# A change to a kernel

A Trainium2 kernel in raw Bass. Each change is traced through the code before it is run; then its result is given, and at the end why.

## The inputs

From the reference program:

~~~python
kernel_name = 'mk_gnn_preln_d2_gnn_r64_57b8d2'
~~~

The reference program's inputs, by name, type and shape:

~~~text
x: float32 [100000, 64]
src: int32 [25000]
dst: int32 [25000]
edge_attr_32: float32 [25000, 32]
L0_gnn_W_conv: float32 [64, 64]
L0_gnn_b_conv: float32 [64]
L0_gnn_W_res: float32 [64, 64]
L0_gnn_b_res: float32 [64]
L0_gnn_gamma: float32 [64]
L0_gnn_beta: float32 [64]
L1_gnn_W_m1: float32 [160, 80]
L1_gnn_b_m1: float32 [80]
L1_gnn_W_m2: float32 [80, 64]
L1_gnn_b_m2: float32 [64]
L1_gnn_W_c1: float32 [128, 96]
L1_gnn_b_c1: float32 [96]
L1_gnn_W_c2: float32 [96, 64]
L1_gnn_b_c2: float32 [64]
~~~

## The kernel

This version passes the check below. Parts that the changes do not touch are left out, as marked.

~~~python
from contextlib import ExitStack
import concourse.bass as bass
from concourse import mybir
F32 = mybir.dt.float32
BF16 = mybir.dt.bfloat16
I32 = mybir.dt.int32
ALU = mybir.AluOpType
ACT = mybir.ActivationFunctionType
AX = mybir.AxisListType.X
P = 128
D = 64
DE = 32
EJ = 4
EW = EJ * D
ER = 2 * EJ
EC = ER * D
EG = P * EJ
R = 16
RD = R * D
K = RD // P
STEP = P * R
HALF = 512
# ... lines 23 to 33 left out
XB = 8
STASH = 9
class Stage:
    def __init__(self, sem, incs=1):
        self.sem, self.incs = sem, incs
    def after(self, step, k=None):
        return step * self.incs + (self.incs if k is None else k)
    def part(self, eng, step, k):
        if step >= 0:
            eng.wait_ge(self.sem, step * self.incs + k)
    def done(self, eng, step):
        self.part(eng, step, self.incs)
class Slots:
    def __init__(self, sems, incs=16):
        self.sems, self.incs = sems, incs
    def of(self, step):
        return self.sems[step % len(self.sems)]
    def after(self, step):
        return (step // len(self.sems) + 1) * self.incs
    def done(self, eng, step):
        if step >= 0:
            eng.wait_ge(self.of(step), self.after(step))
# ... lines 56 to 58 left out
def program(nc, t, out):
# ... lines 60 to 62 left out
    NS = N // STEP
# ... lines 64 to 67 left out
    S = NS + 1
    G = NG + 1
    PAIRS = NS // 2 + 1
    H1, H2 = 80, 96
    with ExitStack() as ctx:
        def sb(name, shape, dt=F32):
            return ctx.enter_context(nc.sbuf_tensor(name, shape, dt))
        def pb(name):
            return ctx.enter_context(nc.psum_tensor(name, [P, 2 * HALF], F32))
        def sem(name):
            return ctx.enter_context(nc.semaphore(name))
        def stage(name, incs=1):
            return Stage(sem(name), incs)
# ... lines 81 to 83 left out
        r_rows = nc.dram_tensor("r_rows", (S, P, RD), F32).ap()
        edge_x = nc.dram_tensor("edge_x", (G, P, EC), F32).ap()
        edge_r = nc.dram_tensor("edge_r", (G, P, EC), F32).ap()
        edge_agg = nc.dram_tensor("edge_agg", (G, P, EW), F32).ap()
        prev_row = nc.dram_tensor("prev_row", (E,), F32).ap()
        next_row = nc.dram_tensor("next_row", (E,), F32).ap()
        ident = sb("ident", [P, P])
        fold = sb("fold", [P, D])
# ... lines 92 to 101 stand in the diff
        for name, n in PACKED:
            at[name] = packed[:, c0:c0 + n]
            c0 += n
        wres2, wc1_node, wc1, wm2 = at["wres2"], at["wc1_node"], at["wc1"], at["wm2"][0:H1, :]
        wconv = at["wconv"][0:D + 1, :]
        wc2 = at["wc2"][0:H2, :]
# ... lines 108 to 114 stand in the diff
        src_idx, dst_idx = edge_idx[:, 0, :], edge_idx[:, 1, :]
        put_first = sb("put_first", [P, G * EJ], I32)
# ... lines 117 to 124 left out
        cT = [sb(f"cT{b}", [H2, 2, HALF]) for b in range(2)]
# ... lines 126 to 134 left out
        rsum = sb("rsum", [P, 2 * S])
        rsq = sb("rsq", [P, S])
        stat = sb("stat", [P, 6, 2 * R + 2 * ER])
        flat = gout[1]
        prev_idx = zero[:, 0:G * EJ].bitcast(I32)
# ... lines 140 to 148 stand in the diff
        esq = [esq_wide[:, q * EC:(q + 1) * EC] for q in range(2)]
        rr = [sb(f"rr{q}", [P, EC]) for q in range(6)]
        prod = sb("prod", [P, EW])
# ... lines 152 to 154 left out
        heT = [sb(f"heT{q}", [P, EG]) for q in range(2)]
        inv = [sb(f"inv{q}", [P, EJ]) for q in range(2)]
        ragg = [sb(f"ragg{q}", [P, EW]) for q in range(2)]
# ... lines 158 to 160 left out
        ga = [weighted[q][:, :, :].rearrange("p j d -> p (j d)")[:, 0:EW] for q in range(2)]
# ... lines 162 to 165 left out
        x2e = [t_[:, :] for t_ in rr[4:6]] + [hT[:, q * EG:(q + 1) * EG] for q in range(2)]
        h2e = [t_[:, q * EG:(q + 1) * EG] for t_ in xt[1:4] for q in range(2)]
        dst_x2 = [t_[:, q * EG:(q + 1) * EG] for t_ in xt[4:6] for q in range(2)]
# ... lines 169 to 177 left out
        bnw = heT[0][:, :].rearrange("p (i d) -> p i d", d=D)
        W = [pb(f"banks{i}") for i in range(4)]
        def bank(i):
            return W[i // 2][:, (i % 2) * HALF:(i % 2 + 1) * HALF]
        bank_sum = bank(3)
        s_w = sem("weights_loaded")
        s_idx = sem("edge_idx_loaded")
        s_near = sem("dst_neighbours_loaded")
        s_same = sem("same_rows_stored")
# ... lines 187 to 193 stand in the diff
        s_bnp = sem("bn_summed")
        A_x = slots("x_loaded", XS)
# ... lines 196 to 204 left out
        A_relu = stage("r_ready", 2)
# ... lines 206 to 223 left out
        E_tc = stage("edge_hT_copied")
        E_r = stage("edge_r_product")
# ... lines 226 to 231 stand in the diff
        G_p = slots("agg_scattered", 4, 16 * EJ)
        G_a = slots("edge_agg_gathered", RS, 16 * EJ)
# ... lines 234 to 251 left out
        B_fin = stage("final_row_ready", 2)
        B_st = slots("final_rows_stored", 4)
# ... lines 254 to 261 stand in the diff
        C_sc = stage("filled_and_summed", 2)
        C_x = stage("edge_x2_summed", 2)
        C_cen = stage("edge_x2_centered")
        C_sq = stage("edge_x2_squared")
        C_ss = stage("edge_x2_squares_summed")
        C_h = stage("edge_h2_ready")
        C_t = stage("edge_h2_transposed")
# ... lines 269 to 289 left out
        def edges_of(g):
            return P if g < NG else PT
        def pair_shape(k):
            return (P, EG) if 2 * k + 1 < G else (D, edges_of(2 * k) * EJ)
        def group_of(n):
            return G - 1 - n
# ... lines 296 to 299 left out
        def is_group(g):
            return 0 <= g < G
        def blocks(a, p):
            return a if p == P else a.rearrange("f (k n) -> f k n", n=P)[:, :, 0:p]
        def rows(a):
            return a.rearrange("p (r d) -> p r d", d=D)
        def side(a, k):
            return a.rearrange("p (j s d) -> p j s d", s=2, d=D)[:, :, k, :]
        def per_row(a, n=D):
            return a.unsqueeze(2).broadcast_to([a.shape[0], a.shape[1], n])
        def cols(a, w):
# ... lines 311 to 316 stand in the diff
        @block.sync
        def _(sp):
            def load_x(s):
                A_ctr.done(sp, s - XS)
                p = nodes_of(s)
                sp.dma_start(xt[s % XS][0:p, :], dense_rows(x, s)).then_inc(A_x.of(s), 16)
# ... lines 323 to 325 left out
            sp.dma_start(packed[:, :], t["weights"]).then_inc(s_w, 16)
# ... lines 327 to 334 left out
            def store_r(s):
                sp.wait_ge(A_relu.sem, A_relu.after(s))
# ... lines 337 to 340 left out
                sp.dma_start(o, i).then_inc(A_st.of(s), 16)
# ... lines 342 to 346 left out
            def stash_x(n0, n1):
                for n in range(n0, n1):
                    g = group_of(n)
                    p = edges_of(g)
                    sp.wait_ge(G_x.of(n), G_x.after(n))
                    sp.dma_start(edge_x[g][0:p, :], x_ring[n % RS][0:p, :]).then_inc(X_st.of(n), 16)
# ... lines 353 to 366 left out
            def load_edge_x(n):
                E_ctr.done(sp, n - 4)
                sp.wait_ge(X_st.of(n), X_st.after(n))
                g = group_of(n)
                p = edges_of(g)
                sp.dma_start(xe[n % 4][0:p, :], edge_x[g][0:p, :]).then_inc(E_x.of(n), 16)
            def load_same(to, a, g, k, p0, p1, loaded):
                c = edges_of(g) * EJ
                sp.dma_start(to[p0:p1, 0:c], a[g * EG:g * EG + c].unsqueeze(0).broadcast_to([p1 - p0, c]))\
                  .then_inc(loaded.of(k), 16)
            def load_next(n):
                E_scan.done(sp, n - 2)
                load_same(same[n % 2], next_row, group_of(n), n, 0, D + 1, E_sm)
# ... lines 380 to 387 stand in the diff
            sp.wait_ge(s_same, 32)
            for n in range(4):
                load_edge_x(n)
            store_r(S - 1)
# ... lines 392 to 406 left out
            def load_rows(s):
                if s < XS:
                    sp.wait_ge(A_ctr.sem, A_ctr.after(S - 1))
# ... lines 410 to 414 left out
                sp.dma_start(blocks(x2T[s % XB][:, :], p), blocks(xT[s], p)).then_inc(B_x.of(s), 16)
            def load_r(s):
                if s == 0:
                    sp.wait_ge(A_rsq.sem, A_rsq.after(S - 1))
                    A_st.all_done(sp, S)
                    sp.wait_ge(s_zero, 16 * S)
                B_x2.done(sp, s - 4)
                p = nodes_of(s)
                sp.dma_start(blocks(rn[s % 4][:, :], p), blocks(r_rows[s], p)).then_inc(B_r.of(s), 16)
            def store_final(s):
                B_fin.done(sp, s)
                p = nodes_of(s)
# ... lines 427 to 439 stand in the diff
                c = edges_of(g) * EJ
                q = (g % 4) * DE
                sp.dma_start(attr[q:q + DE, 0:c], eaT[:, g * EG:g * EG + c]).then_inc(C_ea.of(g), 16)
            def load_prev(n):
# ... lines 444 to 446 left out
                elif n < MS:
                    sp.wait_ge(B_x2.sem, B_x2.after(S - 3))
                load_same(mask[n % MS], prev_row, min(n, G - 1), n, 0, D, C_sm)
                load_same(mask[n % MS], prev_row, max(n - LAG, 0), n, D, P, C_sm)
            def stash_agg(g0, g1):
                for g in range(g0, g1):
                    p = edges_of(g)
                    sp.wait_ge(G_a.of(g), G_a.after(g))
                    sp.dma_start(edge_agg[g][0:p, :], agg_ring[g % RS][0:p, :]).then_inc(Y_st.of(g), 16)
# ... lines 456 to 499 left out
            B_st.all_done(sp, S)
            C_put.all_done(sp, G)
        @block.gpsimd
        def _(pool):
            A = nc.gpsimd
# ... lines 505 to 511 stand in the diff
            limit = pool.to_reg(N - 1)
# ... lines 513 to 515 left out
            def gather(to, table, idx, signal):
                A.indirect_dma_start(to, None, table[:, :], bass.IndirectOffsetOnAxis(ap=idx, axis=0),
                                     bounds_check=limit, oob_is_err=False).then_inc(signal, 16)
            def scatter(table, idx, rows_of, signal):
                A.indirect_dma_start(table[:, :], bass.IndirectOffsetOnAxis(ap=idx, axis=0), rows_of, None,
# ... lines 521 to 556 left out
            pool.wait_ge(s_zero, 16 * S)
# ... lines 558 to 566 left out
        def _(dve):
            V = nc.vector
            def inverse_sqrt(total, tmp, n_mean, eps, done, midway=None):
# ... lines 570 to 577 left out
                done(V.scalar_tensor_tensor(out=a, in0=y, scalar=64.0 / 9, in1=y, op0=ALU.mult, op1=ALU.mult))
                done(V.tensor_tensor(a, a, v, ALU.mult))
                done(V.scalar_tensor_tensor(out=a, in0=a, scalar=-10.0 / 3, in1=a, op0=ALU.add, op1=ALU.mult))
                done(V.scalar_tensor_tensor(out=y, in0=a, scalar=5.0, in1=y, op0=ALU.add, op1=ALU.mult))
            def in_stage(st, step):
                k = [0]
                def done(ins):
                    k[0] += 1
# ... lines 586 to 592 stand in the diff
                V.memset(less_mean[h * D:(h + 1) * D, (1 - h) * D:(2 - h) * D], 0.0)
            for q, value in enumerate((LN_EPS, 4.0 * LN_EPS)):
# ... lines 595 to 615 stand in the diff
                for k in range(2):
                    V.tensor_tensor(flat[0:FP, (3 + k) * FC:(4 + k) * FC], flat[0:FP, k * FC:(k + 1) * FC].bitcast(I32),
# ... lines 618 to 622 left out
                V.tensor_scalar(first[:, :], same_prev, -1.0, 1.0, ALU.mult, ALU.add).then_inc(s_v, 1)
                V.scalar_tensor_tensor(out=put_first[:, :], in0=same_prev, scalar=float(BEYOND), in1=dst_idx,
                                       op0=ALU.mult, op1=ALU.add).then_inc(s_put, 1)
                V.scalar_tensor_tensor(out=put_last[:, :], in0=same_next, scalar=float(BEYOND), in1=dst_idx,
                                       op0=ALU.mult, op1=ALU.add).then_inc(s_put, 1)
# ... lines 628 to 630 left out
            def sum_squares(total, squares, squared, step, st):
                squared.done(dve, step)
                V.tensor_reduce(total, rows(squares), AX, ALU.add).then_inc(st.sem, 1)
# ... lines 634 to 637 left out
            def polish(k, p, c0, c1):
# ... lines 639 to 645 left out
                V.tensor_tensor(a, a, v, ALU.mult).then_inc(A_inv.sem, 1)
# ... lines 647 to 696 left out
            def edge_score(n):
# ... lines 698 to 702 left out
                V.tensor_tensor(rows(prod[0:p, :]), side(t_, 0), side(t_, 1), ALU.mult).then_inc(E_sc.sem, 1)
                dve.wait_ge(E_sc.sem, E_sc.after(n, 1))
                E_exp.done(dve, n - 2)
                V.tensor_reduce(score[n % 2][0:p, :], rows(prod[0:p, :]), AX, ALU.add).then_inc(E_sc.sem, 1)
# ... lines 707 to 712 left out
            def edge_scan(n):
                c = edges_of(group_of(n)) * EJ
                dve.wait_ge(E_wt.sem, E_wt.after(n))
                dve.wait_ge(E_sm.of(n), E_sm.after(n))
# ... lines 717 to 719 left out
                V.tensor_tensor_scan(sums[n % 2][:, 0:c][:, ::-1], same[n % 2][0:D + 1, 0:c][:, ::-1],
                                     bank(4 + n % 2)[0:D + 1, 0:c][:, ::-1], carry,
                                     ALU.mult, ALU.add).then_inc(E_scan.sem, 1)
            def edge_finish(n):
# ... lines 724 to 728 left out
                here = rows(agg_of(g, p))
                V.reciprocal(i_, acc[:, :, D]).then_inc(E_f.sem, 1)
                dve.wait_ge(E_f.sem, E_f.after(n, 1))
                V.tensor_tensor(i_, i_, first[0:p, g * EJ:(g + 1) * EJ], ALU.mult).then_inc(E_f.sem, 1)
                dve.wait_ge(E_f.sem, E_f.after(n, 2))
                V.tensor_tensor(here, acc[:, :, 0:D], per_row(i_), ALU.mult).then_inc(E_f.sem, 1)
            def edge_agg_r(n):
# ... lines 736 to 745 stand in the diff
                    if is_group(n):
                        edge_center(n)
                    if is_group(n - 2):
                        edge_weight(n - 2)
                for n in (a, b):
                    if is_group(n - 4):
                        edge_finish(n - 4)
                    if is_group(n):
                        p = edges_of(group_of(n))
# ... lines 755 to 766 left out
            def link(ins):
                c[0] += 1
                ins.then_inc(s_bnd, 1)
                dve.wait_ge(s_bnd, c[0])
            dve.wait_ge(A_relu.sem, A_relu.after(S - 1))
            dve.wait_ge(A_rsq.sem, A_rsq.after(S - 1))
# ... lines 773 to 796 left out
            def add_r(s):
                p = nodes_of(s)
                here = blocks(x2T[s % XB][:, :], p)
# ... lines 800 to 817 left out
            def add_out(u):
                s, p, c = half_of(u)
                here = blocks(x2T[s % XB][:, c], p)
                dve.wait_ge(B_og.sem, u + 1)
                V.tensor_tensor(here, here, blocks(gout[s % 2][:, c], p), ALU.add).then_inc(B_g.sem, 1)
            def final_half(u):
                s, p, c = half_of(u)
                here = h2[s % 4][0:p, c]
                dve.wait_ge(B_bt.sem, u + 1)
                V.tensor_tensor(here, bank(6)[0:p, :], here, ALU.add).then_inc(B_fin.sem, 1)
# ... lines 828 to 840 left out
            for i in range(PAIRS + 1):
# ... lines 842 to 852 left out
                    sum_x2(b + 2)
                invert_pair(i + 1, lambda: each((final_half, u - 1)))
# ... lines 855 to 863 stand in the diff
                r_ = slice(0 if low else D, P if high else D)
                c_ = EG if low and high else edges_of(n if low else g) * EJ
                if low:
                    dve.wait_ge(C_ft.sem, C_ft.after(n))
                    C_x.done(dve, n - 2)
# ... lines 869 to 871 left out
                dve.wait_ge(C_sm.of(n), C_sm.after(n))
                C_sc.done(dve, n - 1)
                V.tensor_tensor_scan(scanned[n % 2][r_, 0:c_], mask[n % MS][r_, 0:c_], bank(0)[r_, 0:c_],
                                     carry[1 - n % 2][r_, :], ALU.mult, ALU.add).then_inc(C_sc.sem, 1)
                dve.wait_ge(C_sc.sem, C_sc.after(n, 1))
                V.tensor_copy(carry[n % 2][r_, :], scanned[n % 2][r_, c_ - 1:c_]).then_inc(C_sc.sem, 1)
            def sum_x2(g):
                p = edges_of(g)
                c_ = p * EJ
                here = x2e[g % 4][:, 0:c_]
                dve.wait_ge(C_r.sem, C_r.after(g))
                dve.wait_ge(C_xt.sem, C_xt.after(g))
                V.tensor_tensor(here, here, bank(1)[:, 0:c_], ALU.add).then_inc(C_x.sem, 1)
                dve.wait_ge(C_x.sem, C_x.after(g, 1))
                dve.wait_ge(C_sc.sem, C_sc.after(g, 1))
                here = x2e[g % 4][0:D, 0:c_]
                V.scalar_tensor_tensor(out=here, in0=scanned[g % 2][0:D, 0:c_], scalar=bn2[0:D, 0:1], in1=here,
                                       op0=ALU.mult, op1=ALU.add).then_inc(C_x.sem, 1)
# ... lines 890 to 893 left out
            def pair_sum(k):
                w, c_ = pair_shape(k)
                here = outT[k % 2][0:w, 0:c_]
                dve.wait_ge(C_og.sem, C_og.after(k))
                V.tensor_tensor(here, here, dst_x2[k % 4][0:w, 0:c_], ALU.add).then_inc(C_g.sem, 1)
# ... lines 899 to 906 left out
            for i in range(-3, PAIRS + 2):
# ... lines 908 to 918 left out
                if is_group(a + 2):
# ... lines 920 to 933 stand in the diff
        @block.scalar
        def _(act):
            A = nc.scalar
            act.wait_ge(s_w, 16)
            def square(s, ready, summed, st):
# ... lines 939 to 941 left out
                A.activation(sq[s % 2][0:p, :], xc4[s % 4][0:p, :], ACT.Square).then_inc(st.sem, 1)
            def seed_roots(k, p, c0, c1, last_step):
                total, v, root = (stat[0:p, q, c0:c1] for q in (1, 2, 3))
                A_ss.done(act, last_step)
                A.activation(root, total, ACT.Sqrt, bias=root_bias[0:p, 1:2], scale=4.0 / D).then_inc(A_seed.sem, 1)
                A.activation(v, total, ACT.Identity, bias=root_bias[0:p, 0:1], scale=1.0 / D).then_inc(A_seed.sem, 1)
            def copy_hT(s):
                p = nodes_of(s)
                for b in range(2):
# ... lines 951 to 953 left out
                    A.activation(blocks(hT2[s % 2][:, c], p), blocks(W[0][:, c], p), ACT.Copy).then_inc(A_ht.sem, 1)
            def relu_r(s):
# ... lines 956 to 958 left out
                for b in range(2):
                    c = slice(b * HALF, (b + 1) * HALF)
                    act.wait_ge(A_r.sem, A_r.after(s, b + 1))
                    A.activation(blocks(rT[s % 2][:, c], p), blocks(W[1][:, c], p), ACT.Relu, bias=bres2[:, :],
                                 accum_out=rsum[:, 2 * s + b:2 * s + b + 1]).then_inc(A_relu.sem, 1)
            def square_r(s):
                p = nodes_of(s)
                act.wait_ge(A_relu.sem, A_relu.after(s))
# ... lines 967 to 989 left out
            def edge_square(n, p, ready, summed, st):
                ready.done(act, n)
                summed.done(act, n - 2)
                A.activation(esq[n % 2][0:p, :], ec[n % 4][0:p, :], ACT.Square).then_inc(st.sem, 1)
            def edge_exp(n):
# ... lines 995 to 997 left out
                A.activation(weighted[n % 2][0:p, :, D], score[n % 2][0:p, :], ACT.Exp, bias=shift[0:p, :])\
                 .then_inc(E_exp.sem, 1)
            def copy_heT(n):
                p = edges_of(group_of(n))
                act.wait_ge(E_t.sem, E_t.after(n))
                E_r.done(act, n - 2)
                A.activation(blocks(heT[n % 2][:, :], p), blocks(bank(6), p), ACT.Copy).then_inc(E_tc.sem, 1)
            def relu_edges(n):
# ... lines 1006 to 1013 stand in the diff
                act.wait_ge(E_f.sem, E_f.after(n))
                E_stat.done(act, n - 2)
                A.activation(aggsq[n % 2][0:p, :], agg_of(g, p), ACT.Square).then_inc(E_asq.sem, 1)
            def square_group(n):
                if is_group(n):
                    edge_square(n, edges_of(group_of(n)), E_ctr, E_ss, E_sq)
# ... lines 1020 to 1037 left out
            def norm_r(s):
                p = nodes_of(s)
                here = blocks(rn[s % 4][:, :], p)
                act.wait_ge(B_r.of(s), B_r.after(s))
                A.activation(here, here, ACT.Identity, bias=bn2[:, 1:2], scale=bn2[:, 0:1]).then_inc(B_rb.sem, 1)
# ... lines 1043 to 1053 left out
            def gelu_c(u):
# ... lines 1055 to 1057 left out
                to = cT[u % 2]
# ... lines 1059 to 1075 left out
            for u in range(2 * S + 2):
# ... lines 1077 to 1090 left out
                    norm_r(s + 5)
                if u % 4 == 3 and is_step(s + 6):
# ... lines 1093 to 1105 stand in the diff
                C_cen.done(act, g)
                C_ss.done(act, g - 2)
                if g == 0:
                    B_st.done(act, S - 4)
                A.activation(esq[g % 2][0:p, :], bank(3 + g % 2)[0:p, :], ACT.Square).then_inc(C_sq.sem, 1)
            def keep_dst(g):
                p = edges_of(g)
                h = (g % 2) * D
                act.wait_ge(C_x.sem, C_x.after(g))
                C_g.done(act, g // 2 - 4)
                if g == 0:
                    act.wait_ge(B_bt.sem, B_bt.after(S - 1))
                A.activation(dst_x2[(g // 2) % 4][h:h + D, 0:p * EJ], x2e[g % 4][0:D, 0:p * EJ], ACT.Copy)
            def copy_edge(g):
                c = edges_of(g) * EJ
                act.wait_ge(C_t.sem, C_t.after(g))
                C_m1.done(act, g - 4)
                if g == 0:
                    act.wait_ge(B_ss.sem, B_ss.after(S - 1))
                A.activation(pairT[g % 4][:, 0:c], bank(5)[:, 0:c], ACT.Copy).then_inc(C_tc.sem, 1)
            def edge_gelu1(g):
# ... lines 1127 to 1129 left out
                A.activation(m1T[g % 2][0:H1, 0:c], bank(2)[0:H1, 0:c], ACT.Gelu, bias=bm1[:, :]).then_inc(C_g1.sem, 1)
            def edge_gelu2(g):
                c = edges_of(g) * EJ
                act.wait_ge(C_m2.sem, C_m2.after(g))
                here = bank(0)[D:P, 0:c]
                A.activation(here, here, ACT.Gelu, bias=bm2[D:P, :]).then_inc(C_g2.sem, 1)
            def place_dst(g):
                c = edges_of(g) * EJ
                act.wait_ge(C_sc.sem, C_sc.after(g + LAG))
                if is_group(g + LAG):
                    act.wait_ge(C_x.sem, C_x.after(g + LAG))
                A.activation(scanned[g % 2][0:D, 0:c], pairT[g % 4][0:D, 0:c], ACT.Copy).then_inc(C_z.sem, 1)
            def edge_gelu_c(g):
# ... lines 1143 to 1145 left out
                if g == 0:
                    act.wait_ge(B_x2.sem, B_x2.after(S - 1))
# ... lines 1148 to 1155 left out
            for i in range(-2, PAIRS + 2):
# ... lines 1157 to 1163 left out
                for do, g in ((copy_edge, b), (edge_gelu2, q), (place_dst, p), (keep_dst, a + 2), (square_edges, a + 2),
                              (edge_gelu_c, p), (norm_edges, b + 4), (place_dst, q), (square_edges, b + 2),
                              (keep_dst, b + 2), (edge_gelu1, a), (edge_gelu_c, q)):
                    if is_group(g):
                        do(g)
        @block.tensor
        def _(pe):
# ... lines 1171 to 1178 stand in the diff
                    c = (4 * b + i) * P
                    ins = T.transpose(to[:, c:c + p], xc4[s % 4][0:p, c:c + P], ident[0:p, 0:p])
                ins.then_inc(st.sem, 1)
            def r_product(s, b):
# ... lines 1183 to 1185 left out
                A_relu.part(pe, s - 1, b + 1)
                T.matmul(blocks(W[1][:, c], p), wres2[:, :], blocks(hT2[s % 2][:, c], p), start=True, stop=True)\
                 .then_inc(A_r.sem, 1)
            for i in range(PAIRS):
                pair = [s for s in (2 * i, 2 * i + 1) if is_step(s)]
                for s in pair:
                    pe.wait_ge(A_h.sem, A_h.after(s))
                    for b in range(2):
                        A_ht.part(pe, s - 1, b + 1)
                        transpose_h(s, b, W[0], A_t)
# ... lines 1196 to 1202 stand in the diff
                E_scan.done(pe, n - 2)
                for j in range(EJ):
                    ins = T.transpose(bank(4 + n % 2)[0:D + 1, j * p:(j + 1) * p], weighted[n % 2][0:p, j, :],
                                      ident[0:p, 0:p])
                ins.then_inc(E_wt.sem, 1)
            def conv_product(n):
                p = edges_of(group_of(n))
                pe.wait_ge(E_scan.sem, E_scan.after(n))
                E_f.part(pe, n - 2, 3)
                if n < 2:
                    pe.wait_ge(A_ht.sem, A_ht.after(S - 1))
                for j in range(EJ):
                    ins = T.matmul(bank(n % 2)[0:p, j * (D + 1):(j + 1) * (D + 1)], sums[n % 2][:, j * p:(j + 1) * p],
                                   wconv[:, :], start=(j == 0), stop=(j == EJ - 1))
                ins.then_inc(E_acc.sem, 1)
            def transpose_edges(n):
                p = edges_of(group_of(n))
                pe.wait_ge(E_h.sem, E_h.after(n))
                E_tc.done(pe, n - 1)
                for j in range(EJ):
                    ins = T.transpose(bank(6)[:, j * P:j * P + p], ec[n % 4][0:p, j * P:(j + 1) * P], ident[0:p, 0:p])
                ins.then_inc(E_t.sem, 1)
            def edge_r_product(n):
# ... lines 1226 to 1235 stand in the diff
                pe.wait_ge(E_f.sem, E_f.after(n))
                pe.wait_ge(E_ra.sem, E_ra.after(n))
                if n == 0:
                    pe.wait_ge(A_relu.sem, A_relu.after(S - 1))
                T.matmul(bank_sum[:, 0:EW], ones[0:p, :], agg_of(g, p), start=(n == 0), stop=False)
                T.matmul(bank_sum[:, EW:2 * EW], twos[0:p, :], ragg[n % 2][0:p, :], start=False, stop=False)
                pe.wait_ge(E_asq.sem, E_asq.after(n))
                T.matmul(bank_sum[:, EW:2 * EW], ones[0:p, :], aggsq[n % 2][0:p, :], start=False, stop=(n == G - 1))\
# ... lines 1244 to 1249 stand in the diff
                if is_group(a):
                    transpose_edges(a)
# ... lines 1252 to 1265 left out
            T.matmul(bank(4)[:, 0:P], ones[:, :], bnz[:, :, :].rearrange("p a d -> p (a d)"),
                     start=True, stop=True).then_inc(s_bnp, 1)
            def center_x2(u):
                s, b = u // 2, u % 2
                p = nodes_of(s)
# ... lines 1271 to 1277 stand in the diff
                    ins = T.matmul(W[s % 2][0:p, c:c + P], x2T[s % XB][:, c:c + p], less_mean[:, :],
                                   start=(i == 0), stop=(i == 3))
                ins.then_inc(B_cen.sem, 1)
            def transpose_h2(u):
# ... lines 1282 to 1284 left out
                B_fin.part(pe, (u - 4) // 2, u % 2 + 1)
                if u == 0:
                    pe.wait_ge(s_bnd, BN_DONE)
                for i in range(4):
                    c = (4 * b + i) * P
                    ins = T.transpose(bank(6)[:, i * P:i * P + p], h2[s % 4][0:p, c:c + P], ident[0:p, 0:p])
                ins.then_inc(B_t.sem, 1)
            def c_product(u):
# ... lines 1293 to 1297 left out
                for i in range(2):
                    ins = T.matmul(blocks(bank(4 + i)[0:H2, :], p), wc1_node[i * D:i * D + D, :],
                                   blocks(hT[i * D:i * D + D, c], p), start=True, stop=True)
                ins.then_inc(B_c.sem, 1)
            def out_product(u):
# ... lines 1303 to 1306 left out
                for i in range(2):
                    ins = T.matmul(blocks(bank(7)[i * D:i * D + D, :], p), wc2[:, :], blocks(cT[u % 2][:, i, :], p),
                                   start=True, stop=True)
                ins.then_inc(B_o.sem, 1)
            def transpose_back(u):
# ... lines 1312 to 1318 left out
                for i in range(4):
                    c = (4 * b + i) * P
                    ins = T.transpose(bank(6)[0:p, i * P:(i + 1) * P], x2T[s % XB][:, c:c + p], ident[:, :])
                ins.then_inc(B_bt.sem, 1)
# ... lines 1323 to 1336 left out
                    c_product(u)
            def edge_blocks(to, source, p):
# ... lines 1339 to 1355 stand in the diff
                C_sc.part(pe, n - 1, 1)
                for j in range(EJ):
                    ins = T.transpose(bank(0)[0:D, j * p:(j + 1) * p], agg_of(n, p)[:, j * D:(j + 1) * D], ident[0:p, 0:p])
                ins.then_inc(C_ft.sem, 1)
            def center_edges(g):
                p = edges_of(g)
                to = bank(3 + g % 2)
                pe.wait_ge(C_x.sem, C_x.after(g))
                C_h.done(pe, g - 2)
                if g == 1:
                    pe.wait_ge(B_cg.sem, B_cg.after(S - 1))
                for j in range(EJ):
                    ins = T.matmul(to[0:p, j * P:(j + 1) * P], x2e[g % 4][:, j * p:(j + 1) * p], less_mean[:, :],
                                   start=(j == 0), stop=(j == EJ - 1))
                ins.then_inc(C_cen.sem, 1)
            def transpose_pair(g):
# ... lines 1372 to 1374 left out
                for j in range(EJ):
                    ins = T.transpose(bank(5)[:, j * p:(j + 1) * p], h2e[g % 6][0:p, j * P:(j + 1) * P], ident[0:p, 0:p])
                ins.then_inc(C_t.sem, 1)
            def message1(g):
                c = edges_of(g) * EJ
                k = (g % 4) * DE
                pe.wait_ge(C_ea.of(g), C_ea.after(g))
# ... lines 1382 to 1386 left out
            def message2(g):
# ... lines 1388 to 1392 left out
            def edge_c(g):
# ... lines 1394 to 1396 left out
                if g == 0:
                    pe.wait_ge(B_fin.sem, B_fin.after(S - 1))
                T.matmul(bank(6)[0:H2, 0:c], wc1[:, :], scanned[g % 2][:, 0:c], start=True, stop=True)\
                 .then_inc(C_c.sem, 1)
            def pair_out(k):
                C_fin.done(pe, 2 * k - 1)
                if k == 0:
                    pe.wait_ge(B_og.sem, B_og.after(S - 1))
                for g in range(2 * k, min(2 * k + 2, G)):
# ... lines 1406 to 1408 left out
                    ins = T.matmul(bank(7)[h:h + D, 0:c], wc2[:, :], ecT[g % 2][0:H2, 0:c], start=True, stop=True)
                ins.then_inc(C_o.sem, 1)
            def pair_back(k):
# ... lines 1412 to 1414 left out
                for j in range(EJ):
                    ins = T.transpose(bank(7)[0:p, j * P:j * P + w], outT[k % 2][0:w, j * p:(j + 1) * p], ident[0:w, 0:w])
                ins.then_inc(C_bt.sem, 1)
# ... lines 1418 to 1425 stand in the diff
                    pair_out(i - 2)
                for do, g in ((transpose_pair, b), (message2, q), (transpose_agg, b + 2), (transpose_x, b + 2),
                              (center_edges, a + 2)):
                    if is_group(g):
# ... lines 1430 to 1436 stand in the diff
FC = 200
# ... lines 1438 to 1445 stand in the diff
    for h in (slice(0, D), slice(D, P)):
        out["wres2"][h, h] = a["L0_gnn_W_res"]
        out["wc1_node"][h, :] = a["L1_gnn_W_c1"][0:D]
        out["bres2"][h, 0] = a["L0_gnn_b_res"]
        out["bc2"][h, 0] = a["L1_gnn_b_c2"]
# ... lines 1451 to 1458 left out
    for q in range(0, P, DE):
        out["wm1_edge"][q:q + DE, :] = a["L1_gnn_W_m1"][2 * D:2 * D + DE]
    out["bm1"][0:80, 0] = a["L1_gnn_b_m1"]
    out["bm2"][D:P, 0] = a["L1_gnn_b_m2"]
# ... lines 1463 to 1471 stand in the diff
    steps = -(-len(x) // STEP)
    pad = np.zeros((steps * STEP, D), np.float32)
    pad[:len(x)] = x
    pad = pad.reshape(steps, P, K, 2, D).transpose(0, 3, 4, 2, 1)
    return pad.reshape(steps, P, RD)
def edge_layout(src, dst):
    import numpy as np
    E = len(src)
    G = -(-E // EG)
# ... lines 1481 to 1512 left out
~~~

## The check

Each version is built for the chip and then run in the instruction-level simulator with its race detector on. The run must end, and the outputs must be finite and agree with the reference within bounds. A version can fail by a data race, a semaphore race, a deadlock, NaN or inf, wrong values, a read of memory that it has not written, or a refusal by the build. The simulator fills memory that was never written with NaN and refuses most reads of bytes that still belong to an earlier tile.

## Change 1, to the kernel above

~~~diff
--- before.py
+++ after.py
@@ -92,10 +92,8 @@
         less_mean = sb("less_mean", [P, P])
         ones = sb("ones", [P, P])
         twos = sb("twos", [P, P])
-        ones16 = sb("ones16", [D + 1, P], BF16)
         shift = sb("shift", [P, 1])
         root_bias = sb("root_bias", [P, 2])
-        bias16 = sb("bias16", [D + 1, 2, K, D], BF16)
         packed = sb("packed", [P, t["weights"].shape[1]])
         at = {}
         c0 = 0
@@ -108,7 +106,6 @@
         wm1, wm1_edge = at["wm1"], at["wm1_edge"]
         bres2, bm1, bm2, bc1, bc2 = at["bres2"], at["bm1"][0:H1, :], at["bm2"], at["bc1"][0:H2, :], at["bc2"]
         bn_in = at["bn_in"].rearrange("p (k d) -> p k d", k=2)
-        bias_in = at["bias_in"][0:D + 1, :].rearrange("p (k d) -> p k d", k=2)
         bn = sb("bn", [P, 2, D])
         bn2 = sb("bn2", [P, 2])
         edge_idx = sb("edge_idx", [P, 2, G * EJ], I32)
@@ -140,9 +137,6 @@
         next_idx = zero[:, G * EJ:2 * G * EJ].bitcast(I32)
         same_prev = zero[:, 2 * G * EJ:3 * G * EJ]
         same_next = zero[:, 3 * G * EJ:4 * G * EJ]
-        spare = cT[0][:, :, :].rearrange("p a n -> p (a n)")
-        bias_rest = spare[0:D + 1, 0:4 * D].rearrange("p (i b d) -> p i b d", i=2, b=2)
-        bias_part = spare[0:D + 1, 4 * D:7 * D].bitcast(BF16).rearrange("p (i b d) -> p i b d", i=3, b=2)
         agg = sb("agg", [P, G * EW])
         xe = [sb(f"xe{q}", [P, EC]) for q in range(4)]
         ec = [ec_wide[q // 2][:, (q % 2) * EC:(q % 2 + 1) * EC] for q in range(4)]
@@ -187,7 +181,6 @@
         s_c = sem("pool_constants")
         s_m = sem("vector_constants")
         s_v = sem("vector_setup")
-        s_b = sem("vector_bias_parts")
         s_put = sem("put_indices_ready")
         s_zero = sem("agg_rows_zeroed")
         s_bnd = sem("bn_vector")
@@ -226,6 +219,7 @@
         E_relu = stage("edge_r_ready")
         E_st = slots("edge_r_stored", 6)
         E_f = stage("agg_ready", 3)
+        E_rd = stage("dst_r_transposed")
         E_ra = stage("agg_times_r")
         E_asq = stage("agg_squared")
         E_stat = stage("edge_stats_added")
@@ -254,8 +248,7 @@
         C_ld = slots("edge_rows_loaded", 4, 48)
         C_ea = slots("edge_attr_loaded", 4)
         C_sm = slots("same_prev_loaded", MS, 32)
-        C_ga = stage("edge_agg_added")
-        C_rt = stage("edge_r_transposed")
+        C_ga = stage("edge_agg_added", 2)
         C_r = stage("edge_r_normed")
         C_xt = stage("edge_x_transposed")
         C_ft = stage("agg_transposed")
@@ -311,6 +304,10 @@
             return a.unsqueeze(1).broadcast_to([a.shape[0], w, a.shape[1]])
         def agg_of(g, p):
             return agg[0:p, g * EW:(g + 1) * EW]
+        def r_dst(n, p):
+            return bank(2)[0:p, (n % 2) * EW:(n % 2 + 1) * EW]
+        def packed_blocks(a, p):
+            return a if p == P else a[:, 0:p * EJ].rearrange("f (k n) -> f k n", n=p)
         def idx_of(a, g, j, p):
             return a[0:p, g * EJ + j:g * EJ + j + 1]
         block = ctx.enter_context(nc.Block())
@@ -380,8 +377,8 @@
             def store_edge_r(n):
                 sp.wait_ge(E_relu.sem, E_relu.after(n))
                 g = group_of(n)
-                p = edges_of(g)
-                sp.dma_start(edge_r[g][0:p, :], rr[n % 6][0:p, :]).then_inc(E_st.of(n), 16)
+                c = edges_of(g) * EJ
+                sp.dma_start(edge_r[g][:, 0:c], rr[n % 6][:, 0:c]).then_inc(E_st.of(n), 16)
             def zero_rows(s):
                 p = nodes_of(s)
                 sp.dma_start(dense_rows(agg_rows, s), zero[0:p, :]).then_inc(s_zero, 16)
@@ -427,13 +424,14 @@
                 sp.dma_start(dense_rows(out, s), h2[s % 4][0:p, :]).then_inc(B_st.of(s), 16)
             def load_edges(g):
                 C_xt.done(sp, g - 4)
+                C_r.done(sp, g - 4)
                 sp.wait_ge(Y_st.of(g), Y_st.after(g))
                 if g < 4:
                     E_st.all_done(sp, G)
                     sp.wait_ge(E_stat.sem, E_stat.after(G - 1))
                 p = edges_of(g)
                 sp.dma_start(xe[g % 4][0:p, :], edge_x[g][0:p, :]).then_inc(C_ld.of(g), 16)
-                sp.dma_start(rr[g % 4][0:p, :], edge_r[g][0:p, :]).then_inc(C_ld.of(g), 16)
+                sp.dma_start(rr[g % 4][:, 0:p * EJ], edge_r[g][:, 0:p * EJ]).then_inc(C_ld.of(g), 16)
                 sp.dma_start(ga[g % 4][0:p, :], edge_agg[g][0:p, :]).then_inc(C_ld.of(g), 16)
             def load_attr(g):
                 C_m1.done(sp, g - 4)
@@ -505,7 +503,6 @@
             A.memset(ident[:, :], 0.0).then_inc(s_c, 1)
             A.memset(ones[:, :], 1.0)
             A.memset(twos[:, :], 2.0)
-            A.memset(ones16[:, :], 1.0)
             pool.wait_ge(s_c, 1)
             A.affine_select(out=ident[:, :], in_=ident[:, :], compare_op=ALU.not_equal, fill=1.0,
                             base=0, pattern=[[-1, P]], channel_multiplier=1).then_inc(s_c, 1)
@@ -586,7 +583,6 @@
                     ins.then_inc(st.sem, 1)
                     st.part(dve, step, k[0])
                 return done
-            V.memset(bias16[:, :, :, :], 0.0)
             V.memset(stat[:, :, :], 1.0)
             for h in range(2):
                 V.memset(less_mean[h * D:(h + 1) * D, h * D:(h + 1) * D], -1.0 / D)
@@ -595,21 +591,8 @@
                 V.memset(root_bias[:, q:q + 1], value)
             V.memset(shift[:, :], -SHIFT).then_inc(s_m, 1)
             def setup_weights():
-                dve.wait_ge(s_w, 16)
-                V.tensor_copy(bias_part[:, 0, :, :], bias_in[:, :, :]).then_inc(s_b, 1)
-                dve.wait_ge(s_b, 1)
-                for i in range(2):
-                    V.tensor_tensor(bias_rest[:, i, :, :], bias_in[:, :, :] if i == 0 else bias_rest[:, 0, :, :],
-                                    bias_part[:, i, :, :], ALU.subtract).then_inc(s_b, 1)
-                    dve.wait_ge(s_b, 2 + 2 * i)
-                    V.tensor_copy(bias_part[:, i + 1, :, :], bias_rest[:, i, :, :]).then_inc(s_b, 1)
-                    dve.wait_ge(s_b, 3 + 2 * i)
-                for i in range(3):
-                    for b in range(2):
-                        V.tensor_copy(bias16[32 * i:32 * i + 1, b, :, :],
-                                      cols(bias_part[32 * i:32 * i + 1, i, b, :], K)).then_inc(s_b, 1)
                 dve.wait_ge(s_c, 2)
-                V.tensor_tensor(fold[:, :], ident[:, 0:D], ident[:, D:P], ALU.add).then_inc(s_b, 1)
+                V.tensor_tensor(fold[:, :], ident[:, 0:D], ident[:, D:P], ALU.add).then_inc(s_m, 1)
                 V.tensor_tensor(less_mean[:, :], less_mean[:, :], ident[:, :], ALU.add).then_inc(s_m, 1)
             def setup_same():
                 dve.wait_ge(s_near, 32)
@@ -736,10 +719,9 @@
                 g = group_of(n)
                 p = edges_of(g)
                 dve.wait_ge(E_f.sem, E_f.after(n))
-                dve.wait_ge(E_relu.sem, E_relu.after(n))
+                dve.wait_ge(E_rd.sem, E_rd.after(min(n | 1, G - 1)))
                 E_stat.done(dve, n - 2)
-                V.tensor_tensor(rows(ragg[n % 2][0:p, :]), rows(agg_of(g, p)), side(rr[n % 6][0:p, :], 0), ALU.mult)\
-                 .then_inc(E_ra.sem, 1)
+                V.tensor_tensor(ragg[n % 2][0:p, :], agg_of(g, p), r_dst(n, p), ALU.mult).then_inc(E_ra.sem, 1)
             for i in range(PAIRS + 2):
                 a, b = 2 * i, 2 * i + 1
                 for n in (a, b):
@@ -855,9 +837,12 @@
                 each((add_out, u), (relu_half, u + 4), (final_half, u), (relu_half, u + 5))
             def add_agg(g):
                 p = edges_of(g)
-                here = side(rr[g % 4][0:p, :], 1)
+                here = side(xe[g % 4][0:p, :], 1)
+                more = rows(ga[g % 4][0:p, :])
                 dve.wait_ge(C_ld.of(g), C_ld.after(g))
-                V.tensor_tensor(here, here, rows(ga[g % 4][0:p, :]), ALU.add).then_inc(C_ga.sem, 1)
+                V.tensor_tensor(more, more, cols(bn[0:p, 0, :], EJ), ALU.mult).then_inc(C_ga.sem, 1)
+                C_ga.part(dve, g, 1)
+                V.tensor_tensor(here, here, more, ALU.add).then_inc(C_ga.sem, 1)
             def scan(n):
                 g = n - LAG
                 low, high = is_group(n), is_group(g)
@@ -920,14 +905,14 @@
                     sum_x2(a + 2)
                 if is_group(a - 4):
                     pair_sum(i - 2)
-                if is_group(b + 4):
-                    add_agg(b + 4)
+                if is_group(a + 4):
+                    add_agg(a + 4)
                 if 0 <= b + 2 < G + LAG:
                     scan(b + 2)
                 if is_group(b + 2):
                     sum_x2(b + 2)
-                if is_group(a + 6):
-                    add_agg(a + 6)
+                if is_group(b + 4):
+                    add_agg(b + 4)
                 for g in (a - 4, b - 4):
                     if is_group(g):
                         edge_final(g)
@@ -1006,8 +991,9 @@
                 p = edges_of(group_of(n))
                 act.wait_ge(E_r.sem, E_r.after(n))
                 E_st.done(act, n - 6)
-                E_ra.done(act, n - 6)
-                A.activation(rr[n % 6][0:p, :], bank(7)[0:p, :], ACT.Relu).then_inc(E_relu.sem, 1)
+                E_rd.done(act, n - 6)
+                A.activation(packed_blocks(rr[n % 6][:, :], p), blocks(bank(7), p), ACT.Relu, bias=bres2[:, :])\
+                 .then_inc(E_relu.sem, 1)
             def square_agg(n):
                 g = group_of(n)
                 p = edges_of(g)
@@ -1093,13 +1079,13 @@
                     norm_r(s + 6)
             def norm_edges(g):
                 p = edges_of(g)
-                act.wait_ge(C_rt.sem, C_rt.after(g))
+                act.wait_ge(C_ld.of(g), C_ld.after(g))
                 C_cen.done(act, g - 4)
                 if g == 0:
                     act.wait_ge(E_stat.sem, E_stat.after(G - 1))
                     act.wait_ge(B_c.sem, B_c.after(S - 1))
                 c = p * EJ
-                A.activation(x2e[g % 4][:, 0:c], bank(1)[:, 0:c], ACT.Identity, bias=bn2[:, 1:2],
+                A.activation(x2e[g % 4][:, 0:c], rr[g % 4][:, 0:c], ACT.Identity, bias=bn2[:, 1:2],
                              scale=bn2[:, 0:1]).then_inc(C_r.sem, 1)
             def square_edges(g):
                 p = edges_of(g)
@@ -1171,8 +1157,6 @@
             T = nc.tensor
             pe.wait_ge(s_c, 2)
             pe.wait_ge(s_w, 16)
-            b_res = bias16[:, 0, :, :].rearrange("p r d -> p (r d)")
-            b_out = bias16[:, 1, :, :].rearrange("p r d -> p (r d)")
             def transpose_h(s, b, to, st):
                 p = nodes_of(s)
                 for i in range(4):
@@ -1196,7 +1180,6 @@
                 for s in pair:
                     for b in range(2):
                         r_product(s, b)
-            pe.wait_ge(s_b, 12)
             def transpose_weighted(n):
                 p = edges_of(group_of(n))
                 pe.wait_ge(E_w.sem, E_w.after(n))
@@ -1226,10 +1209,18 @@
                 p = edges_of(group_of(n))
                 pe.wait_ge(E_tc.sem, E_tc.after(n))
                 E_relu.done(pe, n - 1)
+                T.matmul(blocks(bank(7), p), wres2[:, :], blocks(heT[n % 2][:, :], p), start=True, stop=True)\
+                 .then_inc(E_r.sem, 1)
+            def transpose_r_dst(n):
+                p = edges_of(group_of(n))
+                pe.wait_ge(E_relu.sem, E_relu.after(n))
+                E_ra.done(pe, n - n % 2 - 1)
+                if n == 0:
+                    pe.wait_ge(A_relu.sem, A_relu.after(S - 1))
+                to = r_dst(n, p)
                 for j in range(EJ):
-                    T.matmul(bank(7)[0:p, j * P:(j + 1) * P], heT[n % 2][:, j * P:j * P + p], wres2[:, :],
-                             start=(j == 0), stop=False)
-                T.matmul(bank(7)[0:p, :], ones16[:, 0:p], b_res, start=False, stop=True).then_inc(E_r.sem, 1)
+                    ins = T.transpose(to[:, j * D:(j + 1) * D], rr[n % 6][0:D, j * p:(j + 1) * p], ident[0:D, 0:D])
+                ins.then_inc(E_rd.sem, 1)
             def edge_stats(n):
                 g = group_of(n)
                 p = edges_of(g)
@@ -1244,6 +1235,9 @@
                  .then_inc(E_stat.sem, 1)
             for i in range(PAIRS + 2):
                 a, b = 2 * i, 2 * i + 1
+                for n in (a - 4, b - 4):
+                    if is_group(n):
+                        transpose_r_dst(n)
                 for n in (a - 2, b - 2):
                     if is_group(n):
                         transpose_weighted(n)
@@ -1271,7 +1265,7 @@
                 pe.wait_ge(B_x2.sem, B_x2.after(s))
                 B_h.part(pe, s - 2, b + 1)
                 if u == 0:
-                    pe.wait_ge(s_m, 2)
+                    pe.wait_ge(s_m, 3)
                     pe.wait_ge(E_f.sem, E_f.after(G - 1))
                 for i in range(4):
                     c = (4 * b + i) * P
@@ -1339,17 +1333,11 @@
                 for j in range(EJ):
                     ins = T.transpose(to[:, j * p:(j + 1) * p], source[0:p, j * P:(j + 1) * P], ident[0:p, 0:p])
                 return ins
-            def transpose_r(g):
+            def transpose_x(g):
                 pe.wait_ge(C_ga.sem, C_ga.after(g))
-                C_x.part(pe, g - 2 if g % 2 else g - 3, 1)
-                C_r.done(pe, g - 1)
+                C_x.part(pe, g - 1, 1)
                 if g == 0:
                     pe.wait_ge(B_h.sem, B_h.after(S - 1))
-                edge_blocks(bank(1), rr[g % 4], edges_of(g)).then_inc(C_rt.sem, 1)
-            def transpose_x(g):
-                pe.wait_ge(C_ld.of(g), C_ld.after(g))
-                C_r.done(pe, min(g + 2 - g % 2, G - 1))
-                C_x.part(pe, g - 1, 1)
                 edge_blocks(bank(1), xe[g % 4], edges_of(g)).then_inc(C_xt.sem, 1)
             def transpose_agg(n):
                 p = edges_of(n)
@@ -1418,8 +1406,8 @@
             for i in range(-2, PAIRS + 2):
                 a, b = 2 * i, 2 * i + 1
                 p, q = a - 2, b - 2
-                for do, g in ((transpose_r, a + 4), (message1, q), (message2, p), (transpose_agg, a + 2),
-                              (transpose_x, a + 2), (transpose_pair, a)):
+                for do, g in ((message1, q), (message2, p), (transpose_agg, a + 2), (transpose_x, a + 2),
+                              (transpose_pair, a)):
                     if is_group(g):
                         do(g)
                 if is_group(a - 4):
@@ -1430,7 +1418,7 @@
                         do(g)
                 if is_group(a - 4):
                     pair_back(i - 2)
-                for do, g in ((edge_c, p), (transpose_r, b + 4), (center_edges, b + 2), (message1, a), (edge_c, q)):
+                for do, g in ((edge_c, p), (center_edges, b + 2), (message1, a), (edge_c, q)):
                     if is_group(g):
                         do(g)
 FP = 125
@@ -1438,8 +1426,7 @@
 BN_PARTS = 4
 BN_DONE = 24
 PACKED = (("wres2", 128), ("wc1_node", 96), ("wc1", 96), ("wm2", 128), ("wconv", 65), ("wc2", 64), ("wm1", 80),
-          ("wm1_edge", 80), ("bres2", 1), ("bm1", 1), ("bm2", 1), ("bc1", 1), ("bc2", 1), ("bn_in", 128),
-          ("bias_in", 128))
+          ("wm1_edge", 80), ("bres2", 1), ("bm1", 1), ("bm2", 1), ("bc1", 1), ("bc2", 1), ("bn_in", 128))
 def packed_weights(a):
     import numpy as np
     out = {name: np.zeros((P, n), np.float32) for name, n in PACKED}
@@ -1463,9 +1450,6 @@
     out["bc1"][0:96, 0] = a["L1_gnn_b_c1"]
     out["bn_in"][:, 0:D] = a["L0_gnn_gamma"]
     out["bn_in"][:, D:2 * D] = a["L0_gnn_beta"]
-    for p in (0, 32, 64):
-        out["bias_in"][p, 0:D] = a["L0_gnn_b_res"]
-        out["bias_in"][p, D:2 * D] = a["L1_gnn_b_c2"]
     return np.concatenate([out[name] for name, _ in PACKED], axis=1)
 def node_layout(x):
     import numpy as np
~~~

### Trace

1. Hunks in order.
   - SBUF: `ones16`, `bias16`, `bias_in`, `spare`, `bias_rest`, `bias_part` and semaphore `s_b` go.
   - Stages: `E_rd` is new, `C_ga` gets incs 2, `C_rt` goes.
   - Helpers: `r_dst` (bank 2, two halves of 256 columns) and `packed_blocks`.
   - SP: `edge_r` is stored and loaded as `[:, 0:c]`; `load_edges` gains `C_r.done(sp, g - 4)`.
   - Pool: the `ones16` memset goes.
   - DVE: setup shrinks and `fold` now increments `s_m`; `edge_agg_r` reads `r_dst`; `add_agg` scales by `bn` and adds into `xe`; its calls move to a+4 and b+4.
   - ACT: `relu_edges` takes a bias and works on feature-major data; `norm_edges` reads `rr`.
   - PE: one matmul into bank 7, new `transpose_r_dst`, wait `s_m` 3, `transpose_r` removed, `transpose_x` waits changed.
   - Host: `bias_in` leaves the packed weights.

2. Layout of r. `heT` holds the transpose of `ec[..., j*P:(j+1)*P]`, so its partitions are s*64+d and its columns are j*128+edge. `T.matmul(blocks(bank(7), p), wres2, blocks(heT...))` gives wres2.T times that, with 128 output partitions and at most 512 columns, one bank. `wres2` is block diagonal with W_res twice, so both sides come out right, and `bres2` holds b_res in both halves. ACT writes `packed_blocks(rr, p)`: for p=128 the whole tile, else `[128, 4, p]` packed, the shape of `blocks(bank(7), p)`. `rr` is `[P, EC]` with EC=512=EG. The bias is a `[P,1]` operand in SBUF, and ACT waited for `s_w` 16 at its start. This closes.

3. `transpose_r_dst`: input `rr[n % 6][0:D, j*p:(j+1)*p]` is `[64, p]`, the identity is `[64, 64]`, and the output is `[p, 64]` at j*64. Partitions 0..63 are s=0, which is what `side(rr, 0)` gave before. The result matches the (j d) layout of `agg_of`. DVE takes one PSUM input (`r_dst`) and one SBUF input, which is legal.

4. Can PE write bank 2 while DVE reads it? The Trainium skill says two engines on the same bank and quadrant collide even at different columns. PE for n=0,1 waits on E_ra step -1 (nothing); for n=2 and n=3 `n - n % 2 - 1` is 1 both times. DVE for n=0 and n=1 waits `E_rd.after(1)`, so both halves are complete before either read. For the last odd-sized pair `min(n | 1, G - 1)` bounds the wait. PE and DVE alternate by pairs; closed.

5. Who else holds bank 2? In the node phase it is `W[1]`, read by `relu_r`; n==0 waits `A_relu.after(S - 1)`. In the later phase `center_x2` writes `W[s % 2]`; before that PE passed `edge_stats(G-1)`, which waits `E_ra.after(n)`. In the first edge phase the other printed code uses banks 0 and 1 (conv), 3 (sums), 4 and 5, 6, 7. No printed overlap.

6. Does the edge loop deadlock? PE trip i starts with `transpose_r_dst(2i-4)`, needing E_relu(2i-4) and E_ra(2i-5). At i=2 these are E_relu(0) and nothing; at i=3 E_relu(2) and E_ra(1). DVE runs `edge_finish(n - 4)` in trip i. The call of `edge_agg_r` is left out; with the same lag of four, E_ra(1) belongs to DVE trip 2, which needs E_rd(1) from the start of PE trip 2. No cycle. Trips reach b-4=2*PAIRS-1, the same bound as `edge_finish`. The call sites of `edge_agg_r` and `edge_r_product` stay unseen; no printed line closes a cycle.

7. Reuse of `rr[n % 6]`: ACT waits E_st(n-6) and `E_rd.done(act, n - 6)`. DVE no longer reads `rr`, so the dropped E_ra wait loses nothing. `heT[n % 2]` is still released by E_r, now attached to the single matmul.

8. First reload in the second edge phase: `rr[0..3]` waits for all E_st and E_stat(G-1). E_stat(G-1) follows E_ra(G-1), which follows E_rd(G-1), so all PE reads of `rr` are over. `x2e[0..1]` are `rr[4:6]`; `norm_edges(0)` waits C_ld(0), which SP issues after `E_st.all_done`. Closed.

9. Slots of four. `rr[g % 4]` is read by ACT and released by C_r(g-4). `xe` is released by C_xt(g-4). `ga` is read by `add_agg(g-4)`, whose C_ga preceded `transpose_x(g-4)`. Waits on C_ld at (g//4+1)*48 are by DVE and ACT; the next 48 on that semaphore comes only after C_xt(g) and C_r(g), hence after both waits. No overshoot.

10. Counting C_ga: `add_agg` now runs at i=-2 for 0 and 1, at i=-1 for 2 and 3, in order. For g=0: multiply gives 1, `C_ga.part(dve, 0, 1)` waits 1, add gives 2, PE waits `after(0)`=2. For g=3 the wait is 7 and PE's is 8. Agrees.

11. Algebra: formerly scale*(r+agg)+shift on side 1, plus x. Now scale*r+shift from ACT and x+scale*agg via bank 1. `bn[0:p, 0, :]` must hold the scale row on every partition. `bn` is `[P, 2, D]`, `bn_in` has gamma in row 0 on all partitions, and `bn2[:, 0:1]` is the scale column; the lines that compute `bn` are left out. Shapes: `rows(ga)` and `cols(bn, EJ)` are both `[p, 4, 64]`.

12. Bank 1: only DVE `sum_x2` reads it now; `transpose_x(g)` waits `C_x.part(pe, g - 1, 1)`, the increment of that read. At g=0 B_h(S-1) is awaited. Does removing `transpose_r(0)` expose `transpose_agg(0)`, which runs before `transpose_x(0)` and has only `C_sc.part(pe, -1, 1)`, a no-op? It writes bank 0, read in the node phase by the step that makes `h2` (B_h). PE must already have run `transpose_h2` for the last u, which reads that `h2`; its leading lines are left out, but its data cannot be valid without B_h. So PE is already past B_h.

13. Progress there: DVE trip i needs loads a+4 and b+4, hence C_xt(a) and C_xt(b), issued in PE trip i-1, and C_r(a), C_r(b). `transpose_x(a+2)` needs C_ga(a+2) from DVE trip i-1. ACT `norm_edges(b+4)` needs C_ld(b+4) and C_cen(b), from trip i-1. No cycle.

14. Setup: `s_m` gets 1 from `shift`, then `fold` and `less_mean`, total 3; PE waits 3. The removed `s_b` waits also ordered the DVE memsets of `less_mean` before the in-place add. Now only `wait_ge(s_c, 2)` stands before it in `setup_weights`, and the Trainium skill warns that same-engine reads after writes are not safe by themselves. The call of `setup_weights` is left out; as a deferred function run after node work with its own waits, the memsets would already be known complete. Nothing printed puts the call directly after them. `packed` on DVE (`bn_in`) is read after `A_relu`, which follows ACT's wait for `s_w`.

15. Weighing: no certain fault. The riskiest new access is DVE's read of bank 2 against PE's writes, closed by `E_rd.after(min(n | 1, G - 1))` with `E_ra.done(pe, n - n % 2 - 1)`. Residual risk lies in the `less_mean` ordering (a race) and in the unseen `bn` lines. The forecast is a pass.

Verdict before the run: it passes the check (chance of passing: 83 in 100).

### Result

The version failed with a data race.

~~~text
RaceCondition: Single-core race (core 0)
WRITE(rr4) without proper synchronization with prior op READ(rr4) which is Activation instruction #1083, but this WRITE is only synchronized with Activation instructions through #1081.
Prior Instruction I-11902 : ACT Activation wait:S[x2_plus_out_transposed]>=98 out=[dt.float32@xt4_set:[[1024, 64], [1, 512]]] in=[dt.float32@rr4_set:[[512, 64], [1, 512]], 0, 1, 0] func=ActivationFunctionType.Copy 
Current Instruction I-11914 : ACT Activation wait:S[edge_x2_centered]>=1 out=[dt.float32@rr4_set:[[512, 128], [1, 512]]] in=[dt.float32@rr0_set:[[512, 128], [1, 512]], dt.float32@bn2_set+1:[[2, 128], [1, 1]], dt.float32@bn2_set:[[2, 128], [1, 1]], 0] func=ActivationFunctionType.Identity  update:S[edge_r_normed]++1
~~~

## Trying a fix

The message sets `norm_edges(4)`, whose Identity activation writes rr4 as `x2e[0]`, against the earlier Copy in `keep_dst(0)`, which reads `x2e[0][0:D]`. The write's wait `edge_x2_centered` >= 1 is `C_cen.done(act, g - 4)`; it covers readers on PE, while `keep_dst` increments nothing. The order used to come indirectly: `norm_edges` waited on `C_rt`, and `transpose_r(g)` waited on `C_r(g - 1)`, a completion later on ACT. The new wait on `C_ld` reaches back only to `C_r(g - 4)`, issued before that Copy, and by the message ACT is known only through #1081, not #1083. A repair must order every Copy before the reuse of its slot. `C_sq` of group g - 4 would not serve, since `square_edges(b + 2)` precedes `keep_dst(b + 2)`. An own count on the Copy covers all four slots.

~~~diff
--- before.py
+++ after.py
@@ -256,4 +256,5 @@
         C_x = stage("edge_x2_summed", 2)
         C_cen = stage("edge_x2_centered")
+        C_keep = stage("edge_x2_kept")
         C_sq = stage("edge_x2_squared")
         C_ss = stage("edge_x2_squares_summed")
@@ -1082,4 +1083,5 @@
                 act.wait_ge(C_ld.of(g), C_ld.after(g))
                 C_cen.done(act, g - 4)
+                C_keep.done(act, g - 4)
                 if g == 0:
                     act.wait_ge(E_stat.sem, E_stat.after(G - 1))
@@ -1102,5 +1104,6 @@
                 if g == 0:
                     act.wait_ge(B_bt.sem, B_bt.after(S - 1))
-                A.activation(dst_x2[(g // 2) % 4][h:h + D, 0:p * EJ], x2e[g % 4][0:D, 0:p * EJ], ACT.Copy)
+                A.activation(dst_x2[(g // 2) % 4][h:h + D, 0:p * EJ], x2e[g % 4][0:D, 0:p * EJ], ACT.Copy)\
+                 .then_inc(C_keep.sem, 1)
             def copy_edge(g):
                 c = edges_of(g) * EJ
~~~

`norm_edges(4)` now waits for one `C_keep` increment, that of `keep_dst(0)`; every later group waits for g - 3, so each slot is free before its rewrite. The Copy stands one trip earlier on ACT, so the wait closes no cycle. One semaphore is added where the change removed two and added one. The remaining risk is a second lost ordering from the removed `C_rt` chain, or the left-out lines that fill `bn`. Chance of passing: 84 in 100.

The patched version passed the check.

The pass confirms that `C_keep` closes the reported pair and that nothing else fails here; the patched version was not run on a chip. It cures the fault and keeps the whole change. The wait names the exact Copy. "The Copy stands one trip earlier on ACT" is printed for odd groups only; for even ones it guesses at the left-out call of `norm_edges`.

## Why change 1 failed

The rule that decides the case comes from the message: program order on ACT does not by itself count as synchronization between one activation's read and a later one's write. The completion of the read itself, or of a later activation, has to be awaited, directly or through other engines, or ACT needs an explicit drain between the two. Before the change the round trip through PE gave that, because `norm_edges(3)` follows `keep_dst(0)` in ACT's printed list for i = -1. Harm on a chip is open: the Trainium skill calls ScalarE's queue strict FIFO, and the stale same-engine accesses that it reports are reads after writes, not a write after a read.

The trace in hindsight. Step 9, "Slots of four", checked `rr`, `xe` and `ga` but skipped the four slots of `x2e`. Step 8 closed `rr[4:6]` for the first use only ("`norm_edges(0)` waits C_ld(0)"). Neither step looked at the reuse of `x2e[0]` at g = 4. Step 15 then placed the residual risk in `less_mean` and the unseen `bn` lines, which was the wrong place.

Listing the readers of `x2e[0]` would have shown `keep_dst`, printed without `then_inc`. Step 1 said that `norm_edges` "reads `rr`" but not that its `C_rt` wait became a `C_ld` wait.

Step 14 also said the memsets "would already be known complete" if the function is deferred; no printed line shows that. The patched version keeps those `less_mean` lines and passes. Step 12 inferred a `B_h` wait from the need for valid data, which is not a quoted wait; the patched version keeps that order too.

To carry over. When a wait on another engine's stage is removed, follow that stage's own waits back and list every read and write they covered, those on the same engine and those with no increment included, then test the next reuse of each slot.
